# A change to a kernel

A Trainium2 kernel in Tile. Each change is traced through the code before it is run; then its result is given, and at the end why.

## The inputs

From the reference program:

~~~python
kernel_name = 'mk_xattn_ffn_d1_seqx_r4_f78b94'
~~~

The reference program's inputs, by name, type and shape:

~~~text
x: float32 [4, 512, 256]
ctx_1024: float32 [4, 1024, 256]
mask_BxS2_ik0: int32 [4, 1024]
L0_xattn_w_q: float32 [256, 256]
L0_xattn_w_k: float32 [256, 256]
L0_xattn_w_v: float32 [256, 256]
L0_xattn_w_o: float32 [256, 256]
L0_ffn_ln1_weight: float32 [256]
L0_ffn_ln1_bias: float32 [256]
L0_ffn_ln2_weight: float32 [256]
L0_ffn_ln2_bias: float32 [256]
L0_ffn_qkv_weight: float32 [384, 256]
L0_ffn_proj_weight: float32 [256, 256]
L0_ffn_router_weight: float32 [8, 256]
L0_ffn_moe_w1: float32 [8, 256, 512]
L0_ffn_moe_w2: float32 [8, 512, 256]
~~~

## The kernel

This version passes the check below. Parts that the changes do not touch are left out, as marked.

~~~python
from contextlib import ExitStack
import concourse.bass as bass
import concourse.tile as tile
from concourse import mybir
from concourse._compat import with_exitstack
F32 = mybir.dt.float32
I32 = mybir.dt.int32
AF = mybir.ActivationFunctionType
ALU = mybir.AluOpType
AX = mybir.AxisListType
PSUM = bass.MemoryType.PSUM
ENGINE = mybir.EngineType
P = 128
B, S, SK, D = 4, 512, 1024, 256
H, DK, KVH, REP = 16, 16, 4, 4
E, F = 8, 512
NQT = S // P
NKC = SK // P
NC = H // 4
KC = D // P
M = B * NC
EPS = 1e-5
SCALE = 0.25
MASKED = -40000.0
AHEAD = 10
PAIRED = 8 * M - AHEAD
VRING = 12
KRING = 3
# ... lines 29 to 37 stand in the diff
C_ID = C_FOLD + P
C_DEN = C_ID + P
C_SPREAD = C_DEN + NC * H
C_KROWS = C_SPREAD + NC * P
C_QROW = C_KROWS + P
C_MAXROW = C_QROW + P
C_RANK = C_MAXROW + P
C_END = C_RANK + E
class Plan:
# ... lines 47 to 49 left out
    def add(
        self, cost, first, last, f, *args, behind=None, lag=1, also=None, vector=0, slack=0
    ):
        waits = [(n, l) for n, l in ((behind, lag), (also, 1)) if n is not None]
        self.pieces.append([cost, first, last, f, args, waits, None, vector, slack])
        return len(self.pieces) - 1
    def chain(self, first, last, pieces, behind=None, other=()):
        slack = last - first - sum(p[1] for p in pieces)
        at = first
        chain = []
        for n, (cost, lag, vector, f, args) in enumerate(pieces):
            at += lag
            behind = self.add(
                cost,
                at,
                at + max(slack * (n + 1) // len(pieces), 0),
                f,
                *args,
# ... lines 68 to 72 left out
            chain.append(behind)
        return chain
    def spread(self, start, end):
        steps = {T: [] for T in range(start, end)}
        left = sorted(range(len(self.pieces)), key=lambda n: (self.pieces[n][2], n))
        for T in range(start, end):
            rate, total = 0.0, 0.0
            for n in left:
# ... lines 81 to 83 left out
            for n in list(left):
                cost, first, last, f, args, waits, _, vector, _ = self.pieces[n]
                done = [(self.pieces[k][6], lag) for k, lag in waits]
                if first > T or not all(d is not None and d + lag <= T for d, lag in done):
                    continue
                if last > T and cost and taken and taken + cost / 2 > rate:
                    continue
                if last > T and vector and taken_vector + vector > self.VECTOR:
                    continue
                self.pieces[n][6] = T
                left.remove(n)
                taken += cost
                taken_vector += vector
        assert not left, [self.pieces[n] for n in left]
        self.level(start, end)
        for n in sorted(range(len(self.pieces)), key=lambda n: (self.pieces[n][2], n)):
            steps[self.pieces[n][6]].append(tuple(self.pieces[n][3:5]))
        return steps
    @staticmethod
    def length(T, cost, vector):
        if T < 0:
            return 0.1 * (cost + vector)
        own, vectors = (3.3, 2.5) if T < PAIRED else (2.2, 0.0)
        tensor = max(own + cost, 4.0 + 0.2 * cost if T < PAIRED else 0.0)
        late = max(vectors + vector - tensor, 0.0)
        return tensor + 0.7 * late + 0.1 * cost**2 + 0.05 * vector**2
    def level(self, start, end):
        cost, vector = dict.fromkeys(range(start, end), 0.0), dict.fromkeys(range(start, end), 0.0)
        follow = {n: [] for n in range(len(self.pieces))}
        for n, piece in enumerate(self.pieces):
            cost[piece[6]] += piece[0]
            vector[piece[6]] += piece[7]
# ... lines 116 to 121 left out
        while moved:
            moved = False
            for n, piece in enumerate(self.pieces):
                at = piece[6]
# ... lines 126 to 158 left out
):
    nc = tc.nc
    keep = ctx.enter_context(tc.tile_pool(name="keep", bufs=1))
    k2 = ctx.enter_context(tc.tile_pool(name="k2", bufs=2))
    k3 = ctx.enter_context(tc.tile_pool(name="k3", bufs=3))
    psw = ctx.enter_context(tc.tile_pool(name="psw", bufs=4, space=PSUM))
    pss = ctx.enter_context(tc.tile_pool(name="pss", bufs=3, space=PSUM))
    pso = ctx.enter_context(tc.tile_pool(name="pso", bufs=1, space=PSUM))
# ... lines 167 to 173 left out
    xt = keep.tile([P, B, NQT, D], F32, name="xt")
# ... lines 175 to 177 left out
    router_sb = keep.tile([P, KC, E], F32, name="router_sb")
    ln_sb = keep.tile([P, 4, KC], F32, name="ln_sb")
    power = keep.tile([P, 1], F32, name="power")
    shared = keep.tile([P, SHARED], F32, name="shared")
    given = [0]
    def part(n, size):
        at = [given[0] + size * i for i in range(n)]
        given[0] += n * size
        return [shared[:, a : a + size] for a in at]
# ... lines 187 to 192 left out
    [qaug_even] = part(1, NQT * SLOT)
# ... lines 194 to 198 left out
    [rows_a] = part(1, FIRST * ROW)
    qaug_odd = rows_a[:, 0 : NQT * SLOT]
    ks_ring = xTe_ring = part(2, D)
    q1_ring = h_ring = part(2, S)
# ... lines 203 to 206 left out
    def turn(ring):
        n = turns[id(ring)] = turns.get(id(ring), -1) + 1
        return ring[n % len(ring)]
    nc.gpsimd.memset(power, -0.5)
    def power_of(v, n, tag, name):
        r = k2.tile([P, n], F32, tag=f"r{tag}", name=f"r{name}")
        nc.gpsimd.tensor_tensor(r, v, power.to_broadcast([P, n]), ALU.pow)
        return r
    def newton(v, r, n, tag, name):
        s = k2.tile([P, n], F32, tag=f"s{tag}", name=f"s{name}")
        nc.vector.scalar_tensor_tensor(s, v, -0.5, r, ALU.mult, ALU.mult)
        nc.vector.tensor_tensor(s, s, r, ALU.mult)
        nc.vector.scalar_tensor_tensor(r, s, 1.5, r, ALU.add, ALU.mult)
    def statistics(src, n, tag, name):
        st = k2.tile([P, n, 6], F32, tag=f"st{tag}", name=f"st{name}")
        mv = k2.tile([P, n, 2], F32, tag=f"mv{tag}", name=f"mv{name}")
        for i in range(n):
            nc.vector.bn_stats(st[:, i, :], src(i))
            nc.vector.bn_aggr(mv[:, i, :], st[:, i, :])
        return mv
    def transposed(dst, src, name, weight=None):
        ps = bank(name)
        for c in range(KC):
            for i in range(2):
                n = 2 * c + i
                nc.tensor.transpose(
                    ps[:, n * P : (n + 1) * P], src(i)[:, c * P : (c + 1) * P], ident
                )
        if weight is None:
            nc.scalar.copy(dst.rearrange("p c m -> p (c m)"), ps)
        else:
            for c in range(KC):
                nc.scalar.activation(
                    dst[:, c, :],
# ... lines 241 to 243 left out
                    scale=ln_sb[:, weight, c : c + 1],
                )
    def wide(name, tag="wide", bufs=2):
        return k2.tile([P, KC, 2 * P], F32, tag=tag, name=name, bufs=bufs)
    def numbers(name, pattern, base, per_partition=0):
        n = 1
        for _, count in pattern:
            n *= count
        i = k2.tile([P, 64], I32, tag="numbers", name=f"{name}_i", bufs=1)
        nc.gpsimd.iota(i[:, 0:n], pattern=pattern, base=base, channel_multiplier=per_partition)
        f = keep.tile([P, n], F32, name=name)
# ... lines 255 to 267 stand in the diff
        nc.gpsimd.affine_select(
            before, ones, pattern=[[1, P]], compare_op=ALU.is_gt, fill=0.0, base=0, channel_multiplier=-1
        )
# ... lines 271 to 277 stand in the diff
        nc.vector.tensor_tensor(
            earlier,
            rank.unsqueeze(1).to_broadcast([P, E, E]),
            rank.unsqueeze(2).to_broadcast([P, E, E]),
            ALU.is_gt,
        )
    def fill(e):
        filled.append(
            nc.sync.dma_start(
                out=table[e * TOKENS : (e + 1) * TOKENS, :].rearrange("(k p) w -> p k w", p=P),
                in_=named["zeros"].unsqueeze(1).to_broadcast([P, TOKENS // P, ROW]),
            )
        )
    def after(inst, others):
        for o in others:
            tc.add_manual_dep(
                inst.ins,
                o.ins.name,
                mybir.DependencyInfo(mybir.DependencyClass.Sync, mybir.DependencyReason.DATA),
                reason="rows of a table",
            )
    keys, values = {}, {}
    HALF = 2 * H
    def norms_of(b, h):
        n = f"n{b}_{h}"
        mv = statistics(lambda i: xt[:, b, 2 * h + i, :], 2, "n", n)
        v = k2.tile([P, 2, 2], F32, tag="vn", name=f"v{n}")
        nc.vector.tensor_scalar(v[:, 0, :], mv[:, :, 1], EPS, None, ALU.add)
        nc.vector.reciprocal(v[:, 1, :], v[:, 0, :])
        nc.vector.tensor_tensor(v[:, 1, :], v[:, 1, :], mv[:, :, 1], ALU.mult)
        nc.vector.tensor_scalar(v[:, 1, :], v[:, 1, :], EPS, None, ALU.add)
        flat = v.rearrange("p a t -> p (a t)")
        return mv, flat, power_of(flat, 4, "n", n)
    def norms_end(b, h, mv, flat, r):
        n = f"{b}_{h}"
        newton(flat, r, 4, "n", f"n{n}")
        both = k2.tile([P, 2], F32, tag="both", name=f"both{n}")
        back = k2.tile([P, 2], F32, tag="back", name=f"back{n}")
        minus = k2.tile([P, 2], F32, tag="minus2", name=f"minus2{n}")
        nc.vector.tensor_tensor(both, r[:, 0:2], r[:, 2:4], ALU.mult)
        nc.vector.tensor_tensor(back, flat[:, 2:4], r[:, 2:4], ALU.mult)
        nc.vector.scalar_tensor_tensor(minus, mv[:, :, 0], -1.0, both, ALU.mult, ALU.mult)
        return both, back, minus
    late = {}
    def products_of(name, b):
        if b < B - 1:
            return k2.tile([P, B - 1, HALF, DK], F32, tag="pr", name=name, bufs=1)
        return late["pool"].tile([P, B, HALF, DK], F32, tag="prlast", name=name, bufs=2)
    def half(b, h):
        n = f"{b}_{h}"
        last = b == B - 1
        mv, *rest = norms_of(b, h)
        yield "D1.7 G1.1"
        both, back, minus = norms_end(b, h, mv, *rest)
        t0 = 2 * h
        if last:
            yield "D1.1!"
        hn = k2.tile([P, 2, D], F32, tag="hn", name=f"hn{n}")
        for i in range(2):
            src = xt[:, b, t0 + i, :]
            of = slice(i, i + 1)
            if last:
                nc.scalar.activation(
                    hn[:, i, :], src, AF.Identity, bias=minus[:, of], scale=both[:, of]
                )
            else:
                nc.vector.tensor_scalar(
                    hn[:, i, :], src, mv[:, i, 0:1], both[:, of], ALU.subtract, ALU.mult
                )
        yield "A1.2!"
        hT = wide(f"hT{n}")
        transposed(hT, lambda i: hn[:, i, :], f"psh{n}", 0)
        yield "P0.5 A1.1!"
        if h == 0:
            keys[b] = keep.tile([P, NQT, KVH * DK], F32, tag=f"keys{b}", name=f"keys{b}")
            values[b] = keep.tile([P, NQT, KVH * DK], F32, tag=f"values{b}", name=f"values{b}")
        q = k2.tile([P, 2, D], F32, tag="q", name=f"q{n}", bufs=1)
        for i in range(2):
# ... lines 356 to 365 left out
            copy = nc.scalar.copy if last else nc.vector.tensor_copy
# ... lines 367 to 378 left out
        if b == 0:
            yield
            yield
            yield
            at = k2.tile([P, HALF, DK], F32, tag="at", name=f"at{n}", bufs=1)
            nc.gpsimd.tensor_copy(grouped(at), of_batch(values, 0))
            yield
        else:
            def engine(j):
                return nc.vector if b >= 2 and j % 2 else nc.gpsimd
            pr = products_of(f"pr{n}", b)
            for j in range(b + 1):
                engine(j).tensor_tensor(
# ... lines 392 to 394 left out
                    ALU.mult,
                )
            yield "D1.5|G2.4"
            sc = k2.tile([P, B, HALF], F32, tag="sc", name=f"sc{n}")[:, 0 : b + 1, :]
            top = k2.tile([P, HALF], F32, tag="top", name=f"top{n}")
            by_head = sc.rearrange("p j n -> p n j")
            over = [P, b + 1, HALF]
            nc.vector.tensor_reduce(sc, pr[:, 0 : b + 1], AX.X, ALU.add)
            nc.vector.tensor_reduce(top, by_head, AX.X, ALU.max)
            nc.vector.tensor_tensor(sc, sc, top.unsqueeze(1).to_broadcast(over), ALU.subtract)
            if last:
                yield "D3!"
            nc.scalar.activation(sc, sc, AF.Exp, scale=SCALE)
            yield "A2.9"
            nc.vector.tensor_reduce(top, by_head, AX.X, ALU.add)
            nc.vector.reciprocal(top, top)
            nc.vector.tensor_tensor(sc, sc, top.unsqueeze(1).to_broadcast(over), ALU.mult)
            yield "D1"
            at = k2.tile([P, HALF, DK], F32, tag="at", name=f"at{n}", bufs=1)
            pr = products_of(f"pv{n}", b)
            for j in range(b + 1):
                engine(j).tensor_tensor(
                    grouped(pr[:, j] if j or last else at),
# ... lines 418 to 420 left out
                    .unsqueeze(3)
                    .to_broadcast([P, 2 * KVH, REP, DK]),
                    ALU.mult,
                )
            if last:
                yield "D1.5|G2.4"
                nc.vector.tensor_reduce(
                    at.rearrange("p n d -> p (n d)"),
                    pr.rearrange("p j n d -> p (n d) j"),
                    AX.X,
                    ALU.add,
                )
            for j in range(1, 1 if last else b + 1):
                (nc.vector if b == 2 else nc.gpsimd).tensor_tensor(at, at, pr[:, j], ALU.add)
            yield "D2.2!"
        aT = wide(f"aT{n}")
        rows_of = at.rearrange("p (i h) d -> p i (h d)", i=2)
        transposed(aT, lambda i: rows_of[:, i, :], f"psa{n}")
        yield "P0.5 A0.6!"
        h2 = k2.tile([P, 2, D], F32, tag="h2", name=f"h2{n}", bufs=1)
        for i in range(2):
            ps = bank(f"psp{n}_{i}")
# ... lines 443 to 449 left out
                )
            nc.vector.scalar_tensor_tensor(
                h2[:, i, :], hn[:, i, :], back[:, i : i + 1], ps[:, 0:D], ALU.mult, ALU.add
            )
            yield "P0.9 D0.5"
        mv2 = statistics(lambda i: h2[:, i, :], 2, "m", f"m{n}")
        v = k2.tile([P, 2], F32, tag="vm", name=f"vm{n}")
# ... lines 457 to 466 stand in the diff
        for i in range(2):
            nc.vector.tensor_scalar(
                rows[:, i, 0:D], h2[:, i, :], mv2[:, i, 0:1], r[:, i : i + 1], ALU.subtract, ALU.mult
            )
        yield "D1.4!"
        xT = wide(f"xT{n}")
        transposed(xT, lambda i: rows[:, i, :], f"psx{n}", 2)
        yield "P0.5 A1.1!"
# ... lines 475 to 484 left out
        small = [P, 2, E]
        lg = k2.tile(small, F32, tag="lg", name=f"lg{n}")
        m = k2.tile([P, 2, 1], F32, tag="m", name=f"m{n}")
        lgs = ps[:, 0 : 2 * E].rearrange("p (i e) -> p i e", e=E)
        nc.vector.tensor_reduce(m, lgs, AX.X, ALU.max)
        nc.vector.tensor_tensor(lg, lgs, m.to_broadcast(small), ALU.subtract)
        if last:
            yield "P1 D0.4!"
        nc.scalar.activation(lg, lg, AF.Exp)
        yield "A2.8"
        nc.vector.tensor_reduce(m, lg, AX.X, ALU.add)
        nc.vector.reciprocal(m, m)
        nc.vector.tensor_tensor(lg, lg, m.to_broadcast(small), ALU.mult)
        cand = k2.tile(small, F32, tag="cand", name=f"cand{n}")
# ... lines 499 to 520 stand in the diff
        nc.tensor.matmul(ps[:, E : 2 * E], before, chosen[:, 1, :], start=True, stop=False)
        nc.tensor.matmul(ps[:, E : 2 * E], ones, chosen[:, 0, :], start=False, stop=True)
        for i in range(2):
            nc.tensor.matmul(
                ps[:, 2 * E : 3 * E], ones, chosen[:, i, :], start=(i == 0), stop=(i == 1)
            )
        place = k2.tile(small, F32, tag="place", name=f"place{n}")
        nc.vector.tensor_tensor(
            place,
            ps[:, 0 : 2 * E].rearrange("p (i e) -> p i e", e=E),
            base.unsqueeze(1).to_broadcast(small),
            ALU.add,
        )
        nc.vector.tensor_tensor(base, ps[:, 2 * E : 3 * E], base, ALU.add)
        nc.vector.tensor_tensor(
            picks, picks, place.unsqueeze(1).to_broadcast([P, 2, 2, E]), ALU.mult
        )
        pos = k2.tile([P, 2, 2], F32, tag="pos", name=f"pos{n}")
# ... lines 539 to 563 stand in the diff
            out=table,
            out_offset=bass.IndirectOffsetOnAxis(ap=index, axis=0),
            in_=rows,
            in_offset=None,
            bounds_check=E * TOKENS - 1,
            oob_is_err=False,
        )
# ... lines 571 to 617 stand in the diff
            ge,
            n.unsqueeze(2).to_broadcast(over),
# ... lines 620 to 635 stand in the diff
            incl.unsqueeze(1).to_broadcast(over),
# ... lines 637 to 680 stand in the diff
            n = at0 + i
            row = nc.sync.value_load(at[0:1, 0, n : n + 1], min_val=0, max_val=E * TOKENS - P)
            inst = nc.sync.dma_start(out=rows[:, i, :], in_=table[bass.ds(row, P), :])
# ... lines 684 to 699 stand in the diff
            nc.sync.dma_start(
                out=w_sb[:, e * n : (e + 1) * n].rearrange("p (c f) -> p c f", f=width),
                in_=source[e].rearrange("(c p) f -> p c f", p=P),
            )
    tc_order = tc.manual_schedule(engines=ORDERED)
    ctx.enter_context(tc_order)
    on, onT, oraw = {}, {}, {}
    def divide(m):
        b, g = divmod(m, NC)
        if g == 0:
            on[b] = keep.tile([P, NQT, D], F32, tag="on", name=f"on{b}")
        ps = bank(f"psd{m}")
        for t in range(NQT):
# ... lines 713 to 715 left out
        o = ps.rearrange("p (t j d) -> p t j d", t=NQT, d=2 * DK)
        rec = k2.tile([P, NQT, 4], F32, tag="rec", name=f"rec{m}")
        nc.vector.reciprocal(rec, o[:, :, :, DK])
        nc.vector.tensor_tensor(
            on[b][:, :, 4 * g * DK : 4 * (g + 1) * DK].rearrange("p t (j d) -> p t j d", d=DK),
            o[:, :, :, 0:DK],
            rec.unsqueeze(3).to_broadcast([P, NQT, 4, DK]),
            ALU.mult,
        )
    def transpose_o(b, h):
        onT[b, h] = wide(f"onT{b}_{h}", "onT", 1)
        transposed(onT[b, h], lambda i: on[b][:, 2 * h + i, :], f"pso{b}_{h}")
    def project_o(b, t):
        h, i = divmod(t, 2)
        ps = bank(f"psp{b}_{t}")
# ... lines 731 to 738 left out
        nc.vector.tensor_tensor(xt[:, b, t, :], ps[:, 0:D], xt[:, b, t, :], ALU.add)
    halves = {(b, h): half(b, h) for b in range(B) for h in range(2)}
    with ExitStack() as actx:
        a1 = actx.enter_context(tc.tile_pool(name="a1", bufs=1))
        a2 = actx.enter_context(tc.tile_pool(name="a2", bufs=2))
        wk_sb, wq_sb, wv_sb = (w.rearrange("p (c m) -> p c m", c=KC) for w in w_ring)
        mask_sb = xn_all[0 : B * NKC, 0:P].bitcast(I32)
# ... lines 746 to 764 left out
        nc.sync.dma_start(out=xt[:, 0], in_=x[0].rearrange("(t p) d -> p t d", p=P))
# ... lines 766 to 769 left out
        for b in range(1, B):
            nc.sync.dma_start(out=xt[:, b], in_=x[b].rearrange("(t p) d -> p t d", p=P))
# ... lines 772 to 809 left out
        def rotate(engine, dst, src, f):
            a = turn(ra_ring).rearrange("p (h d) -> p h d", d=DK)
            r = turn(rb_ring).rearrange("p (h d) -> p h d", d=DK)
            def over(x):
# ... lines 814 to 837 left out
        def project_k(b, kc):
# ... lines 839 to 852 left out
            spot = spots[kc] if b == 0 else kaug[n % KRING]
# ... lines 854 to 858 left out
        def transpose_k(b, kc):
            ps = bank(f"pskt{b}_{kc}")
            spot = spots[kc] if b == 0 else kaug[(b * NKC + kc) % KRING]
# ... lines 862 to 943 left out
        def maximum(m, c, j):
# ... lines 945 to 948 left out
            rows = slice(32 * j, 32 * j + 32)
# ... lines 950 to 963 left out
        def numerators(m, kc, j, own=True):
            b, g = divmod(m, NC)
            rows = slice(32 * j, 32 * j + 32)
# ... lines 967 to 998 left out
        START, END = -AHEAD, 8 * M + 1
# ... lines 1000 to 1006 left out
        for b in range(B):
            first = 32 * b - 32
            if b:
                turned, projected = [], []
                for kc in range(NKC):
                    p = plan.add(
                        0.86,
                        first + (6 if kc > 3 else 1),
                        first + 4 + 11 * kc // 5,
# ... lines 1016 to 1022 left out
                    projected.append(p)
                    turned.append(
                        plan.add(
                            0.45,
                            first,
                            first + 6 + 11 * kc // 5,
# ... lines 1029 to 1037 left out
                for h in range(2):
                    p = plan.add(0, first + 1, first + 3 + 3 * h, statistics_x, b, h, vector=1.4)
                    p = plan.add(
                        0,
                        first + 4,
                        first + 10 + 3 * h,
# ... lines 1044 to 1051 left out
                    x = p = plan.add(
                        0.45, first, first + 12 + 3 * h, transpose_x, b, h, behind=p, lag=2, also=q
                    )
                    for t in (2 * h, 2 * h + 1):
                        q = p = queries[b] = plan.add(
                            0.86, first, first + 13 + 3 * h + t % 2, project_q, b, t, behind=p
                        )
            v = None
            for kc in range(NKC):
                start = 32 * b - 10 + kc if kc >= 4 else kc if b == 1 else 32 * b - 34 + kc
                start = max(start, START + 1)
                last = min(32 * b + kc - 2, 8 * M - 31)
                v = p = plan.add(0.86, start, last, project_v, b, kc, behind=v, lag=0)
                k = projected[kc] if b else None
                if kc == 3 and b + 1 < B:
                    plan.add(0, start, 32 * b + 2, load_ctx, b + 1, 1, behind=p, lag=0, also=k)
                if kc == 7 and b + 2 < B:
                    plan.add(0, start, 32 * b + 6, load_ctx, b + 2, 0, behind=p, lag=0, also=k)
            if b == B - 1:
                continue
            p = divided[b * NC + NC - 1]
            for h in range(2):
                q = plan.add(0.45, 32 * b + 34, 32 * b + 36 + h, transpose_o, b, h, behind=p)
                for t in (2 * h, 2 * h + 1):
                    p = plan.add(
                        0.86, 32 * b + 35, 32 * b + 38 + h, project_o, b, t, behind=q, vector=0.4
# ... lines 1078 to 1084 stand in the diff
                last = start + (28, 34, 0)[b] if b < 2 else END - 2 + h
                chain = plan.chain(start, last, parts, behind=p, other=chain)
                p = None
            if b == 1:
                lists_due = chain[-1]
        for m in range(M):
            if m:
                plan.add(
# ... lines 1093 to 1098 left out
                    behind=queries.get(m // NC),
# ... lines 1100 to 1104 left out
        for e in range(E):
            plan.add(0, 2 + 5 * e, 2 + 5 * e, fill, e)
        first_list = plan_list(keep, FIRST, "a", False)
# ... lines 1108 to 1110 left out
        p = plan.add(0, 8 * M - 8, END - 2, load_list, "a", FIRST, rows_a, behind=p)
# ... lines 1112 to 1146 left out
        for T, work in enumerate(
            (
                ((project_k, 0, 6),),
                ((transpose_k, 0, 4), (project_k, 0, 7)),
                ((transpose_k, 0, 5),),
                ((transpose_k, 0, 6), (transpose_k, 0, 7), (others_memory,)),
            ),
            START,
        ):
            steps[T][0:0] = [(f, args) for f, *args in work]
        for T in range(START, END):
# ... lines 1158 to 1160 left out
            if m >= M:
                for j in range(4):
                    if n < M:
                        numerators(n, kc, j, own=j < 2)
# ... lines 1165 to 1172 left out
                        maximum(m, c, 2 * i + 1)
                    if n >= 0:
                        numerators(n, kc, 2 * i + 1 - half_)
                if half_ == 0 and T >= 1:
                    products(*divmod(T - 1, 8))
            if m < M and c == 7:
                maxima_done(m)
            for f, args in steps.get(T, ()):
# ... lines 1181 to 1186 stand in the diff
        ps = bank(f"psxe{k}")
        for c in range(KC):
            nc.tensor.transpose(ps[:, c * P : (c + 1) * P], x[:, c * P : (c + 1) * P], ident)
        xT_of[k] = turn(xTe_ring).rearrange("p (c m) -> p c m", c=KC)
        for c in range(KC):
            nc.scalar.activation(
                xT_of[k][:, c, :],
                ps[:, c * P : (c + 1) * P],
                AF.Identity,
                bias=ln_sb[:, 3, c : c + 1],
                scale=ln_sb[:, 2, c : c + 1],
            )
    def expert_up(k, c):
        if c == 0:
            weights_of[k] = nc.tensor.value_load(tiles[k][3], min_val=0, max_val=(E - 1) * KC * F)
            ps_of[k] = pss.tile([P, F], F32, tag="s", name=f"psu{k}")
        nc.tensor.matmul(
            ps_of[k],
# ... lines 1205 to 1209 left out
        if c == KC - 1:
            h_of[k] = turn(h_ring)
            nc.scalar.activation(h_of[k], ps_of[k], AF.Gelu_apprx_tanh)
    def expert_h(k):
# ... lines 1214 to 1216 left out
        nc.scalar.copy(h_of[k], ps)
    def expert_down(k, c):
        if c == 0:
            ps_of[k] = pso.tile([P, 512], F32, tag="av", name=f"psy{k}")[:, 0:D]
        for f in range(2 * c, 2 * c + 2):
            nc.tensor.matmul(
                ps_of[k],
                h_of[k][:, f * P : (f + 1) * P],
                w2_sb[:, bass.ds(weights_of[k] + f * D, D)],
                start=(f == 0),
                stop=(f == F // P - 1),
            )
        if c == 0:
# ... lines 1230 to 1251 stand in the diff
        for h in range(2):
            transpose_o(B - 1, h)
            yield "P0.5 A0.6!"
            for t in (2 * h, 2 * h + 1):
                project_o(B - 1, t)
            yield "P1.7 D0.5!"
            begin(halves[B - 1, h], "c")
    def last_list():
        yield from plan_list(epool, LISTS[2], "c", True)
# ... lines 1261 to 1266 stand in the diff
    def passed(work):
        at = clock["P"]
        for together in work.rstrip("!").split():
            ends = []
            for item in together.split("|"):
                clock[item[0]] = max(clock[item[0]], at) + float(item[1:])
                ends.append(clock[item[0]])
            at = max(ends) + HOP
        return at if work.endswith("!") else at - EARLY
    def begin(work, name=None):
        going[work] = clock["P"], name
    def others():
        for work in list(going):
            while work in going and going[work][0] <= clock["P"]:
                name = going[work][1]
                done = next(work, None)
                if done is None:
                    del going[work]
                    if name == "c" and not any(n == "c" for _, n in going.values()):
                        begin(last_list())
                else:
# ... lines 1288 to 1294 stand in the diff
        (0, expert_x, (), "P0.3 A1"),
    )
    begin(third())
    begin(second())
    others()
    n = 0
    while going or n < len(tiles) + 3:
        if n < len(tiles) or not going:
            for behind, piece, args, work in PIECES:
                k = n - behind
                if not 0 <= k < len(tiles):
                    continue
                piece(k, *args)
                passed(work)
                name, i = tiles[k][0:2]
# ... lines 1310 to 1320 stand in the diff
    inv_freq = (1.0 / 10000.0 ** (np.arange(0, DK, 2, dtype=np.float32) / np.float32(DK))).astype(np.float32)
    angles = np.arange(SK, dtype=np.float32)[:, None] * inv_freq[None, :]
    cos, sin = np.cos(angles).T, np.sin(angles).T
    c[:, C_ID : C_ID + P] = np.eye(P, dtype=np.float32)
    c[:, C_RANK : C_RANK + E] = np.arange(E, 0, -1)
    for j in range(4):
        for d in range(DK):
# ... lines 1328 to 1346 left out
def _laid_out(inputs):
    import numpy as np
    a = {k: np.asarray(v) for k, v in inputs.items()}
    wo = np.zeros((NC, 4, 2 * DK, D), np.float32)
# ... lines 1351 to 1370 left out
def kernel(**inputs):
    import concourse.bacc as bacc
    import numpy as np
    from concourse.bass_utils import run_bass_kernel_spmd
    nc = bacc.Bacc("TRN2", target_bir_lowering=False, num_devices=1)
    arrays, args = {}, []
    for name, a in _laid_out(inputs).items():
        a = np.ascontiguousarray(a)
        arrays[f"in_{name}_dram"] = a
        args.append(
            nc.dram_tensor(
# ... lines 1382 to 1384 left out
    args.append(nc.dram_tensor("out_0_dram", (B, S, D), F32, kind="ExternalOutput").ap())
    with tile.TileContext(nc) as tc:
        kernel_body(tc, *args)
    r = run_bass_kernel_spmd(nc, [arrays], core_ids=[0])
    return r.results[0]["out_0_dram"]
~~~

## The check

Each version is built for the chip and then run in the instruction-level simulator with its race detector on. The run must end, and the outputs must be finite and agree with the reference within bounds. A version can fail by a data race, a semaphore race, a deadlock, NaN or inf, wrong values, a read of memory that it has not written, or a refusal by the build. The simulator fills memory that was never written with NaN and refuses most reads of bytes that still belong to an earlier tile. Tile gives a tile its slot at its first write; tiles of one tag take their slots in the order in which the code first writes them, while other ready work may be reordered; a deadlock over slots is found when the kernel is built.

## Change 1, to the kernel above

~~~diff
--- before.py
+++ after.py
@@ -29,9 +29,9 @@
 ROW = D + E + 1
 TOKENS = B * S
 FAR = 1.0e6
-FIRST, SECOND = 9, 17
+FIRST, SECOND, TILES, EARLY_ALL = 9, 17, 39, 14
 SHARED = 2 * E * KC * F + FIRST * ROW + 2 * D + 2 * S + 3 * D
-LISTS = (FIRST, SECOND - FIRST, 39 - SECOND)
+LISTS = (FIRST, SECOND - FIRST, TILES - SECOND)
 ORDERED = {ENGINE.PE, ENGINE.Activation, ENGINE.DVE, ENGINE.Pool, ENGINE.SP}
 C_ROPE = 0
 C_FOLD = C_ROPE + SK
@@ -255,13 +255,15 @@
         nc.gpsimd.tensor_copy(f, i[:, 0:n])
         return f
     table = tc.dram_tile([E * TOKENS, ROW], F32, name="table")
-    filled, scattered, padded = [], [], []
+    given_rows = tc.dram_tile([2 * TOKENS, D], F32, name="given_rows")
+    filled, scattered, returned = [], [], []
+    gate = keep.tile([P, B, NQT, 2], F32, name="gate")
     named = {}
     def prepare():
-        token = named["token"] = numbers("token", [[P, B * NQT]], 0, 1)
+        named["token"] = numbers("token", [[P, B * NQT]], TOKENS, 1)
         zeros = named["zeros"] = keep.tile([P, ROW], F32, name="zeros")
         nc.gpsimd.memset(zeros, 0.0)
-        nc.gpsimd.tensor_copy(zeros[:, ROW - 1 : ROW], token[:, 0:1])
+        nc.gpsimd.memset(zeros[:, ROW - 1 : ROW], FAR)
         ones = named["ones"] = keep.tile([P, P], F32, name="ones")
         nc.gpsimd.memset(ones, 1.0)
         before = named["before"] = keep.tile([P, P], F32, name="before")
@@ -271,7 +273,6 @@
         base0 = named["base0"] = numbers("base0", [[TOKENS, E]], 0)
         named["count"] = numbers("count", [[1, max(LISTS)]], 0)
         named["full"] = numbers("full", [[P, TOKENS // P]], P)
-        named["pad0"] = numbers("pad0", [[-P, 2], [TOKENS, E]], P - 1, -1)
         base = named["base"] = keep.tile([P, E], F32, name="base")
         nc.gpsimd.tensor_copy(base, base0)
         earlier = named["earlier"] = keep.tile([P, E, E], F32, name="earlier")
@@ -457,10 +458,6 @@
         nc.vector.tensor_scalar(v, mv2[:, :, 1], EPS, None, ALU.add)
         r = power_of(v, 2, "m", f"m{n}")
         nc.gpsimd.tensor_tensor(xt[:, b, t0 : t0 + 2, :], xt[:, b, t0 : t0 + 2, :], h2, ALU.add)
-        nc.sync.dma_start(
-            out=out[b].rearrange("(t p) d -> p t d", p=P)[:, t0 : t0 + 2, :],
-            in_=xt[:, b, t0 : t0 + 2, :],
-        )
         yield "D1.4 G0.7"
         newton(v, r, 2, "m", f"m{n}")
         rows = k2.tile([P, 2, ROW], F32, tag="rows", name=f"rows{n}")
@@ -499,22 +496,23 @@
         left = k2.tile(small, F32, tag="left", name=f"left{n}")
         ranks = rank.unsqueeze(1).to_broadcast(small)
         picks = k2.tile([P, 2, 2, E], F32, tag="picks", name=f"picks{n}")
-        def largest(dst, src):
-            nc.vector.tensor_reduce(m, src, AX.X, ALU.max)
-            nc.vector.tensor_tensor(cand, src, m.to_broadcast(small), ALU.is_equal)
+        def largest(dst, src, k):
+            g = gate[:, b, t0 : t0 + 2, k : k + 1]
+            nc.vector.tensor_reduce(gate[:, b, t0 : t0 + 2, k], src, AX.X, ALU.max)
+            nc.vector.tensor_tensor(cand, src, g.to_broadcast(small), ALU.is_equal)
             nc.vector.tensor_tensor(cand, cand, ranks, ALU.mult)
             nc.vector.tensor_reduce(m, cand, AX.X, ALU.max)
             nc.vector.tensor_tensor(dst, cand, m.to_broadcast(small), ALU.is_equal)
-        largest(picks[:, 0], lg)
+        largest(picks[:, 0], lg, 0)
         yield "D1.7"
         nc.vector.scalar_tensor_tensor(left, picks[:, 0], -2.0, lg, ALU.mult, ALU.add)
-        largest(picks[:, 1], left)
+        largest(picks[:, 1], left, 1)
         chosen = k2.tile(small, F32, tag="chosen", name=f"chosen{n}")
         nc.vector.tensor_tensor(chosen, picks[:, 0], picks[:, 1], ALU.add)
-        nc.vector.tensor_tensor(rows[:, :, D : D + E], lg, chosen, ALU.mult)
+        nc.gpsimd.tensor_copy(rows[:, :, D : D + E], picks[:, 0])
         token = named["token"]
         nc.gpsimd.tensor_copy(rows[:, :, D + E], token[:, NQT * b + t0 : NQT * b + t0 + 2])
-        yield "D1.6 G0.2!"
+        yield "D1.5 G0.4!"
         base, before, ones = named["base"], named["before"], named["ones"]
         ps = bank(f"psr{n}")
         nc.tensor.matmul(ps[:, 0:E], before, chosen[:, 0, :], start=True, stop=True)
@@ -539,25 +537,12 @@
         nc.vector.tensor_reduce(pos, picks, AX.X, ALU.add)
         index = k2.tile([P, 2, 2], I32, tag="index", name=f"index{n}")
         nc.vector.tensor_copy(index, pos)
-        if b == 0 and h == 0:
-            index_of_pads = pads(chosen, place)
         yield "P1.1 D1"
-        if b == 0 and h == 0:
-            for i in range(2):
-                source = products_of(f"padrows{i}", 0)[:, 0].rearrange("p n d -> p (n d)")[:, 0:ROW]
-                nc.gpsimd.memset(source, 0.0)
-                nc.gpsimd.tensor_copy(source[:, ROW - 1 : ROW], token[:, i : i + 1])
-                for e in range(E):
-                    scatter(index_of_pads[:, i, e : e + 1], source, padded, "pads")
-                    if len(padded) == 1:
-                        after(padded[0], filled)
-                    if e % 4 == 3:
-                        yield
         for i in range(2):
             for k in range(2):
                 scatter(index[:, k, i : i + 1], rows[:, i, :], scattered, "rows")
                 if len(scattered) == 1:
-                    after(scattered[0], padded + filled)
+                    after(scattered[0], filled)
             yield "G2.6"
     def scatter(index, rows, group, name):
         inst = nc.gpsimd.indirect_dma_start(
@@ -571,47 +556,16 @@
         tc.declare_no_dep(inst.ins, group=name, reason="each writes rows of its own")
         tc.add_to_no_dep_group(name, inst.ins)
         group.append(inst)
-    def pads(chosen, place):
-        small = [P, 2, E]
-        spot = k2.tile(small, F32, tag="spot", name="spot", bufs=1)
-        big = k2.tile(small, F32, tag="big", name="big", bufs=1)
-        first = k2.tile(small, F32, tag="first", name="first", bufs=1)
-        flat = named["base0"].unsqueeze(1).to_broadcast(small)
-        pad0 = named["pad0"].rearrange("p (i e) -> p i e", e=E)
-        nc.vector.tensor_tensor(first, place, flat, ALU.subtract)
-        nc.vector.tensor_tensor(first, first, pad0, ALU.add)
-        nc.vector.tensor_tensor(spot, first, flat, ALU.is_lt)
-        nc.vector.tensor_tensor(big, spot, chosen, ALU.add)
-        nc.vector.scalar_tensor_tensor(first, big, FAR, first, ALU.mult, ALU.add)
-        index = k2.tile(small, I32, tag="pads", name="pads", bufs=1)
-        nc.vector.tensor_copy(index, first)
-        return index
     PARTS = [
         (0, 1, 1.7), (0, 2, 1.9), (0.45, 1, 0), (1.3, 1, 0.4), (1.3, 1, 0.4), (0, 1, 0), (0, 2, 1.8),
         (0, 1, 0.8), (0, 1, 0), (0.45, 2, 0), (0.86, 1, 0.5), (0.86, 1, 0.5), (0, 1, 1.4),
         (0, 2, 1.3), (0.45, 1, 0), (0.9, 1, 0.4), (0, 1, 1.7), (0, 1, 1.6), (1.1, 1, 1), (0, 1, 0),
         (0, 1, 0),
     ]
-    PADS = [(0, 1, 0), (0, 2, 0), (0, 2, 0), (0, 2, 0)]
-    def cumulated(pool, counts, name):
-        pairs = pool.tile([P, E, E], F32, tag="pairs", name=f"pairs{name}")
-        nc.vector.tensor_tensor(
-            pairs, named["earlier"], counts.unsqueeze(1).to_broadcast([P, E, E]), ALU.mult
-        )
-        excl = pool.tile([P, E], F32, tag="excl", name=f"excl{name}")
-        incl = pool.tile([P, E], F32, tag="incl", name=f"incl{name}")
-        nc.vector.tensor_reduce(excl, pairs, AX.X, ALU.add)
-        nc.vector.tensor_tensor(incl, excl, counts, ALU.add)
-        return excl, incl
     done = keep.tile([P, E], F32, name="done")
     nc.vector.memset(done, 0.0)
     planned = {}
-    def plan_list(pool, T, name, last):
-        base, base0, count = named["base"], named["base0"], named["count"]
-        n = pool.tile([P, E], F32, tag=f"ln{name}", name=f"ln{name}")
-        nc.vector.tensor_tensor(n, base, base0, ALU.subtract)
-        if last:
-            nc.vector.tensor_scalar(n, n, float(P - 1), None, ALU.add)
+    def in_tiles(dst, n, name):
         ge = k2.tile([P, E, TOKENS // P], F32, tag="sc", name=f"ge{name}")
         over = [P, E, TOKENS // P]
         nc.vector.tensor_tensor(
@@ -620,16 +574,39 @@
             named["full"].unsqueeze(1).to_broadcast(over),
             ALU.is_ge,
         )
-        nc.vector.tensor_reduce(n, ge, AX.X, ALU.add)
-        nc.vector.tensor_tensor(n, n, done, ALU.subtract)
-        excl, incl = cumulated(pool, n, name)
-        yield "D1.7"
+        nc.vector.tensor_reduce(dst, ge, AX.X, ALU.add)
+    def rows_so_far(pool, more, name):
+        n = pool.tile([P, E], F32, tag=f"ln{name}", name=f"ln{name}")
+        nc.vector.scalar_tensor_tensor(
+            n, named["base"], more, named["base0"], ALU.add, ALU.subtract
+        )
+        return n
+    def plan_list(pool, T, name, last):
+        base0, count, G = named["base0"], named["count"], 2 * E if last else E
+        n = pool.tile([P, G], F32, tag=f"lh{name}", name=f"lh{name}")
+        if last:
+            start = late["start"]
+            in_tiles(n[:, E:], rows_so_far(pool, P - 1.0, name), name)
+            nc.vector.tensor_tensor(n[:, E:], n[:, E:], start[:, E:], ALU.subtract)
+            nc.vector.tensor_tensor(n[:, 0:E], start[:, E:], start[:, 0:E], ALU.subtract)
+            earlier = late["earlier"]
+        else:
+            start, earlier = done, named["earlier"]
+            in_tiles(n, rows_so_far(pool, 0.0, name), name)
+            nc.vector.tensor_tensor(n, n, done, ALU.subtract)
+        pairs = pool.tile([P, G, G], F32, tag=f"pairs{G}", name=f"pairs{name}")
+        nc.vector.tensor_tensor(pairs, earlier, n.unsqueeze(1).to_broadcast([P, G, G]), ALU.mult)
+        excl = pool.tile([P, G], F32, tag=f"excl{G}", name=f"excl{name}")
+        incl = pool.tile([P, G], F32, tag=f"incl{G}", name=f"incl{name}")
+        nc.vector.tensor_reduce(excl, pairs, AX.X, ALU.add)
+        nc.vector.tensor_tensor(incl, excl, n, ALU.add)
+        yield "D2.2"
         end = pool.tile([P, 1], F32, tag=f"lend{name}", name=f"lend{name}")
-        nc.vector.tensor_scalar(end, incl[:, E - 1 : E], -1.0, None, ALU.add)
+        nc.vector.tensor_scalar(end, incl[:, G - 1 : G], -1.0, None, ALU.add)
         which = pool.tile([P, T], F32, tag=f"which{T}", name=f"which{name}")
         nc.vector.tensor_scalar(which, count[:, 0:T], end, None, ALU.min)
-        past = pool.tile([P, T, E + 1], F32, tag=f"past{T}", name=f"past{name}")
-        over = [P, T, E]
+        past = pool.tile([P, T, G + 1], F32, tag=f"past{T}", name=f"past{name}")
+        over = [P, T, G]
         nc.vector.memset(past[:, :, 0:1], 1.0)
         nc.vector.tensor_tensor(
             past[:, :, 1:],
@@ -637,44 +614,59 @@
             which.unsqueeze(2).to_broadcast(over),
             ALU.is_le,
         )
-        hot = pool.tile([P, T, E], F32, tag=f"hot{T}", name=f"hot{name}")
-        nc.vector.tensor_tensor(hot, past[:, :, 0:E], past[:, :, 1:], ALU.subtract)
-        v = pool.tile([P, E], F32, tag=f"lv{name}", name=f"lv{name}")
-        nc.vector.tensor_tensor(v, done, excl, ALU.subtract)
-        nc.vector.scalar_tensor_tensor(v, v, float(P), base0, ALU.mult, ALU.add)
+        hot = pool.tile([P, T, G], F32, tag=f"hot{T}", name=f"hot{name}")
+        nc.vector.tensor_tensor(hot, past[:, :, 0:G], past[:, :, 1:], ALU.subtract)
+        v = pool.tile([P, G // E, E], F32, tag=f"lv{name}", name=f"lv{name}")
+        flat = v.rearrange("p s e -> p (s e)")
+        nc.vector.tensor_tensor(flat, start, excl, ALU.subtract)
+        nc.vector.scalar_tensor_tensor(
+            v,
+            v,
+            float(P),
+            base0.unsqueeze(1).to_broadcast([P, G // E, E]),
+            ALU.mult,
+            ALU.add,
+        )
         if not last:
             step = pool.tile([P, E], F32, tag=f"lstep{name}", name=f"lstep{name}")
             nc.vector.tensor_scalar(step, excl, -1.0, float(T), ALU.mult, ALU.add)
             nc.vector.tensor_scalar(step, step, 0.0, None, ALU.max)
             nc.vector.tensor_tensor(step, step, n, ALU.min)
             nc.vector.tensor_tensor(done, done, step, ALU.add)
-        yield "D2.2"
+        yield "D2.4"
         sums = pool.tile([P, 2, T], F32, tag=f"sums{T}", name=f"sums{name}")
-        temp = pool.tile([P, T, E], F32, tag=f"temp{T}", name=f"temp{name}")
-        nc.vector.tensor_tensor(temp, hot, v.unsqueeze(1).to_broadcast(over), ALU.mult)
+        temp = pool.tile([P, T, G], F32, tag=f"temp{T}", name=f"temp{name}")
+        nc.vector.tensor_tensor(temp, hot, flat.unsqueeze(1).to_broadcast(over), ALU.mult)
         nc.vector.tensor_reduce(sums[:, 0, :], temp, AX.X, ALU.add)
         nc.vector.scalar_tensor_tensor(
             sums[:, 0, :], which, float(P), sums[:, 0, :], ALU.mult, ALU.add
         )
         nc.vector.tensor_reduce(sums[:, 1, :], past[:, :, 1:], AX.X, ALU.add)
+        if last:
+            nc.vector.scalar_tensor_tensor(
+                sums[:, 1, :], past[:, :, E], -float(E), sums[:, 1, :], ALU.mult, ALU.add
+            )
         nc.vector.tensor_scalar(sums[:, 1, :], sums[:, 1, :], float(KC * F), None, ALU.mult)
         at = pool.tile([P, 2, T], I32, tag=f"list{T}", name=f"list{name}")
         nc.vector.tensor_copy(at, sums)
+        beyond = None
         if last:
-            valid = pool.tile([P, T], F32, tag="valid", name=f"valid{name}")
-            nc.vector.tensor_scalar(valid, count[:, 0:T], end, None, ALU.is_le)
-            nc.vector.tensor_tensor(hot, hot, valid.unsqueeze(2).to_broadcast(over), ALU.mult)
-        planned[name] = hot, at
-        yield "D1.8"
-    tiles, lists, gate, number = [], {}, {}, {}
+            beyond = pool.tile([P, T], F32, tag="beyond", name=f"beyond{name}")
+            nc.vector.tensor_scalar(
+                beyond, count[:, 0:T], end, FAR, ALU.is_gt, ALU.mult
+            )
+            nc.vector.tensor_tensor(hot[:, :, 0:E], hot[:, :, 0:E], hot[:, :, E:], ALU.add)
+        planned[name] = hot[:, :, 0:E], at, beyond
+        yield "D2"
+    tiles, lists, number = [], {}, {}
     def memory_of(name, what, shape, kind):
         return (keep if name == "a" else late["pool"]).tile(
             shape, kind, tag=f"{what}{name}", name=f"{what}{name}"
         )
     def load_list(name, T, memory):
-        hot, at = planned["c" if name == "d" else name]
+        hot, at, beyond = planned["c" if name == "d" else name]
         at0 = FIRST if name == "d" else 0
-        hot = hot[:, at0 : at0 + T, :]
+        of = slice(at0, at0 + T)
         rows = memory.rearrange("p (t w) -> p t w", w=ROW)
         first, end = {"a": (0, 16), "b": (16, 24), "c": (24, 32), "d": (0, 0)}[name]
         for i in range(T):
@@ -684,16 +676,22 @@
             if i == 0:
                 after(inst, scattered[first:end])
             tiles.append((name, i, rows[:, i, :], at[0:1, 1, n : n + 1]))
-        gate[name] = memory_of(name, "gate", [P, T, 1], F32)
         number[name] = memory_of(name, "number", [P, T, 1], I32)
-        lists[name] = rows, hot
+        lists[name] = rows, hot[:, of, :], None if beyond is None else beyond[:, of]
     def gates(name, i0, i1):
-        rows, hot = lists[name]
+        rows, hot, beyond = lists[name]
         of = slice(i0, i1)
-        g8 = k2.tile([P, 9, E], F32, tag="g8", name=f"g8{name}{i0}", bufs=1)[:, 0 : i1 - i0, :]
+        T = i1 - i0
+        g8 = k2.tile([P, LISTS[2] - FIRST, E], F32, tag="g8", name=f"g8{name}{i0}", bufs=1)[:, 0:T, :]
+        to = k2.tile([P, LISTS[2] - FIRST], F32, tag="to", name=f"to{name}{i0}", bufs=1)[:, 0:T]
         nc.vector.tensor_tensor(g8, rows[:, of, D : D + E], hot[:, of, :], ALU.mult)
-        nc.vector.tensor_reduce(gate[name][:, of, 0], g8, AX.X, ALU.add)
-        nc.vector.tensor_copy(number[name][:, of, 0], rows[:, of, D + E])
+        nc.vector.tensor_reduce(to, g8, AX.X, ALU.add)
+        nc.vector.scalar_tensor_tensor(
+            to, to, -float(TOKENS), rows[:, of, D + E], ALU.mult, ALU.add
+        )
+        if beyond is not None:
+            nc.vector.tensor_tensor(to, to, beyond[:, of], ALU.add)
+        nc.vector.tensor_copy(number[name][:, of, 0], to)
     def load_weights(e):
         n = KC * F
         for w_sb, source, width in ((w1_sb, moe_w1, F), (w2_sb, moe_w2, D)):
@@ -1078,7 +1076,7 @@
                     )
             for h in range(2):
                 start = 32 * b + (40 if b < 2 else 38) + 4 * h
-                parts = PARTS[:-2] + PADS + PARTS[-2:] if b + h == 0 else PARTS
+                parts = PARTS
                 if b == 2:
                     parts = parts[: -1 - 5 * h]
                 parts = [(cost, lag, vector, next, (halves[b, h], None)) for cost, lag, vector in parts]
@@ -1181,6 +1179,18 @@
                 f(*args)
     epool = ctx.enter_context(tc.tile_pool(name="experts", bufs=1))
     late["pool"] = epool
+    earlier = late["earlier"] = epool.tile([P, 2 * E, 2 * E], F32, name="earlier2")
+    nc.gpsimd.memset(earlier, 1.0)
+    nc.gpsimd.affine_select(
+        earlier,
+        earlier,
+        pattern=[[1, 2 * E], [-1, 2 * E]],
+        compare_op=ALU.is_gt,
+        fill=0.0,
+        base=0,
+        channel_multiplier=0,
+    )
+    start = late["start"] = epool.tile([P, 2 * E], F32, name="start")
     xT_of, weights_of, h_of, ps_of = {}, {}, {}, {}
     def expert_x(k):
         x = tiles[k][2]
@@ -1230,22 +1240,51 @@
             return
         name, i, _, _ = tiles[k]
         y = turn(y_ring)
-        nc.scalar.activation(y, ps_of[k], AF.Copy, scale=gate[name][:, i, :])
-        nc.gpsimd.indirect_dma_start(
-            out=out.rearrange("b s d -> (b s) d"),
+        nc.scalar.copy(y, ps_of[k])
+        inst = nc.gpsimd.indirect_dma_start(
+            out=given_rows,
             out_offset=bass.IndirectOffsetOnAxis(ap=number[name][:, i, :], axis=0),
             in_=y,
             in_offset=None,
-            bounds_check=TOKENS - 1,
-            oob_is_err=True,
-            compute_op=ALU.add,
-        )
-    ENDS = {"a": (FIRST,), "b": (LISTS[1],), "c": (2, FIRST), "d": (5, LISTS[2] - FIRST)}
+            bounds_check=2 * TOKENS - 1,
+            oob_is_err=False,
+        )
+        tc.declare_no_dep(inst.ins, group="results", reason="each writes rows of its own")
+        tc.add_to_no_dep_group("results", inst.ins)
+        returned.append(inst)
+    def final(b):
+        y = epool.tile([P, 2, NQT, D], F32, tag="prlast", name=f"y{b}", bufs=2)
+        for h in range(2):
+            of = slice(2 * h, 2 * h + 2)
+            for k in range(2):
+                row = k * TOKENS + b * S + 2 * h * P
+                inst = nc.sync.dma_start(
+                    out=y[:, k, of, :],
+                    in_=given_rows[row : row + 2 * P, :].rearrange("(t p) d -> p t d", p=P),
+                )
+                if h + k == 0:
+                    after(inst, {0: returned[0:early], B - 1: returned[early:]}.get(b, ()))
+        yield "G4"
+        for h in range(2):
+            of = slice(2 * h, 2 * h + 2)
+            for t in (2 * h, 2 * h + 1):
+                for k, dst, add in ((0, y[:, 0, t, :], xt[:, b, t, :]), (1, y[:, 1, t, :], y[:, 0, t, :])):
+                    nc.vector.scalar_tensor_tensor(
+                        dst, y[:, k, t, :], gate[:, b, t, k : k + 1], add, ALU.mult, ALU.add
+                    )
+            nc.sync.dma_start(
+                out=out[b].rearrange("(t p) d -> p t d", p=P)[:, of, :], in_=y[:, 1, of, :]
+            )
+            yield "D1.9"
+    early = SECOND + EARLY_ALL
+    ENDS = {"a": (FIRST,), "b": (LISTS[1],), "c": (2, FIRST), "d": (LISTS[2] - FIRST,)}
     def second():
         yield from halves[2, 0]
         yield from halves[2, 1]
         yield from plan_list(epool, LISTS[1], "b", False)
         load_list("b", LISTS[1], epool.tile([P, LISTS[1] * ROW], F32, name="rows_b"))
+        in_tiles(start[:, E:], rows_so_far(epool, P - 1.0, "till"), "till")
+        nc.vector.tensor_copy(start[:, 0:E], done)
     def third():
         divide(M - 1)
         yield "A0.7 P0.5 D0.8!"
@@ -1261,6 +1300,9 @@
         load_list("c", FIRST, rows_a)
         rest = LISTS[2] - FIRST
         load_list("d", rest, epool.tile([P, rest * ROW], F32, name="rows_d"))
+    def finals():
+        for b in range(B - 1):
+            yield from final(b)
     clock = dict.fromkeys("PADG", 0.0)
     HOP, EARLY = 0.15, 2.5
     going = {}
@@ -1288,7 +1330,7 @@
                     going[work] = passed(done), name
     PIECES = (
         (3, expert_down, (0,), "P0.9"),
-        (3, expert_down, (1,), "P0.9 A0.5 G1.6"),
+        (3, expert_down, (1,), "P0.9 A0.5 G1.2"),
         (2, expert_h, (), "P0.5 A0.6"),
         (1, expert_up, (0,), "P0.9"),
         (1, expert_up, (1,), "P0.9 A0.65"),
@@ -1310,11 +1352,15 @@
                 starts = (0,) + ENDS[name]
                 if piece is expert_x and i in starts:
                     gates(name, i, starts[starts.index(i) + 1])
+                if piece is expert_down and args == (1,) and len(returned) == early:
+                    begin(finals())
                 others()
             n += 1
         else:
             clock["P"] = min(at for at, _ in going.values())
             others()
+    for _ in final(B - 1):
+        pass
 def _constants():
     import numpy as np
     c = np.zeros((P, C_END), np.float32)
~~~

### Trace

1. The hunks, in order.
 - Constants: `TILES, EARLY_ALL = 39, 14`; `LISTS[2]` stays 22.
 - DRAM tile `given_rows` [4096, 256], SBUF `gate` [P, 4, 4, 2], list `returned`; token base becomes TOKENS; the last column of `zeros` becomes FAR; `pad0` goes.
 - `half`: the store of xt to `out` goes; `largest` writes `gate`; rows carry `picks[:, 0]`; the pad scatters and their yields go.
 - `pads`, `PADS` and `cumulated` go; `in_tiles` and `rows_so_far` are new; `plan_list` handles G = 8 or 16 groups.
 - `load_list`/`gates`: destination numbers `to` replace gate values; `beyond` is added.
 - `parts = PARTS`; `earlier2` and `start` in epool.
 - `expert_down` scatters plain rows to `given_rows`; `final`, `finals`, `early` = 31, `ENDS`; the till count in `second`; the loop starts `finals`.

2. Removed pads. The old loop yielded at e = 3 and 7 for two values of i, so four yields, and PADS held four pieces. Both go together, so the 21 pieces stay aligned with the generator. The wait `after(padded[0], filled)` went with the pad scatters, and `after(scattered[0], padded + filled)` became `after(scattered[0], filled)`. Later scatters sit behind that one on the Pool queue, so they issue after its wait.

3. Row destinations. `token` is 2048 + 128*t + p. In `gates`, g8 is the row's first-pick one-hot times the tile's expert, and `to` = sum * -2048 + token column. For t = 0, p = 5: first pick gives 5, second pick gives 2053. The last token gives 2047 or 4095, within `bounds_check` 4095. A padding row has zeros and FAR, so index 1000000, skipped under `oob_is_err=False`. With `beyond` it is 2000000, still a good int32. The float values are below 2^24, hence exact. Each of the 4096 (token, pick) rows then has one writer, provided each real tile appears once.

4. Gate values. `largest(picks[:, 0], lg, 0)` reduces into `gate[:, b, t0:t0+2, 0]`, shape [P, 2]. The second call runs on lg - 2*pick, whose maximum is the second probability. These are the values that `lg * chosen` carried before. `final` reads `gate[:, b, t, k:k+1]` as a [P, 1] scalar; all 32 columns are written by the eight halves. `picks` is later multiplied in place on VectorE after the Pool copy of `picks[:, 0]`; the two touch a tracked tile, so the write waits.

5. Last list. `earlier2` keeps 1 where g - g' > 0, so `excl` sums smaller groups, as the rank form did. With `start[:, 0:8]` = done and `start[:, 8:]` = ceil at the till point, n[0:8] is their difference and n[8:16] is final ceil minus till. `hot` is past[g] - past[g+1]; an empty group repeats incl and gives 0. The weight index counts incl <= which, a group number 0..15, and `past[:, :, E]` is 1 exactly for groups 8 and up, so 8 is subtracted. First trip: which = 0 falls in the first nonempty group, row (start - excl)*128 + base0 + 0. Past the end, `which` repeats end, and `beyond` makes FAR. For a non-last list G = 8, `v` is [P, 1, 8] and `flat` [P, 8], which agrees with `done` and `excl`.

6. Do 39 and 14 suffice? Batches 0..2 make 3072 rows; floors sum to at least (3072 - 1016)/128 = 16.06, so 17 full tiles exist for lists a and b. Ceilings sum to at most (3072 + 1016)/128 = 31.9, so 31, and 31 - 17 = 14. Overall (4096 + 1016)/128 = 39.9 gives 39. So after 31 results every row of batches 0..2 is out, if `base` at the till point excludes batch 3.

7. Does it? `second` evaluates the till count after plan b, while `third` runs beside it. Working the host clock: third's first yield moves P to 1.35. `second` has the last scatter of half (2,0), then six pieces of (2,1), then the list; a rough estimate puts the till count near P = 16. Half (3,0) begins only after divide, transpose and projection, near P = 10, then needs statistics, `"D1.1!"`, `"A1.2!"`, `"P0.5 A1.1!"`, projections, scores and router before its `base` update, well beyond 25. The order holds with a wide margin. The same count settles tag "sc": `ge` for till is emitted before sc of (3,0) and (3,1), so it does not stand between two live holders.

8. Reading `given_rows`. `final(0)`'s first load gets `after(..., returned[0:31])`. Is `final(1)` unguarded? SP issues in order, and its loads follow the load whose sequencer wait covers those 31 completions. The DMA queue does not order completion, but the wait is on semaphores, which the Trainium skill gives as the ordering that counts. `final(3)` adds returned[31:39], and the first 31 were already waited for. Results 31 to 38 name only batch 3 rows or FAR, so they are disjoint from the reads of batches 0..2. SP's blocking is harmless: `load_list` d was emitted earlier and the results need only earlier work.

9. Tag "prlast". y is 2*4*256 = 2048 floats, and the products 4*32*16 = 2048 floats, so two slots of one size. `finals` starts at result 31, after list c existed and hence after the halves ended. y2 takes the slot of y0, whose last reader is its store, already issued on SP. No cycle appears. `final` multiplies with both inputs starting at partition 0.

10. `gates`: g8 has 13 rows; ENDS d is (13,), b is 8, c is 2 and 9. Each slice fits. The ScalarE copy of PSUM into y is legal, and the indirect DMA runs from Pool. xt keeps its own buffer and is now read late; nothing printed rewrites it after the Pool add.

11. Space. keep and k2 change by a few hundred bytes. epool grows by about 4 to 5 KiB (earlier2 1 KiB, pairs16 1 KiB, wider past, hot and temp at 704 bytes each), after a1 and a2 close. The total cannot be formed from the printed lines.

12. Forecast. The riskiest new access is the load of `given_rows` in `final(0)` while eight more results are to come; the bound 17 + 14 = 31 with `after(inst, returned[0:early])` closes it. No fault was found; the remaining doubt is epool space and the overlap tracking of `given_rows`. A pass is expected.

Verdict before the run: it passes the check (chance of passing: 80 in 100).

### Result

The version passed the check.

## Why change 1 passed

A near version deadlocked:

~~~text
DeadlockException: Deadlock detected!
Tile y2_8730 (needed by I-8731, InstDMACopy from kernel.py::1261) is waiting for a slot of tag 'prlast' of pool 'experts' (bufs=2); all of that tag's slots are held by y0_8720, y1_8725.
If the tiles on a line above must be live at the same time, raise bufs= for their tag or give some of them another tag.
  line 1430, in kernel: with tile.TileContext(nc) as tc:
~~~

From that version to this one:

~~~diff
--- before.py
+++ after.py
@@ -1301,4 +1301,7 @@
         rest = LISTS[2] - FIRST
         load_list("d", rest, epool.tile([P, rest * ROW], F32, name="rows_d"))
+    def finals():
+        for b in range(B - 1):
+            yield from final(b)
     clock = dict.fromkeys("PADG", 0.0)
     HOP, EARLY = 0.15, 2.5
@@ -1351,6 +1354,5 @@
                     gates(name, i, starts[starts.index(i) + 1])
                 if piece is expert_down and args == (1,) and len(returned) == early:
-                    for b in range(B - 1):
-                        begin(final(b))
+                    begin(finals())
                 others()
             n += 1
~~~

The change could most easily have broken in `final`, where `y` is drawn with `tag="prlast"` and `bufs=2` although batches 0 to 2 need three such tiles. `finals()` keeps it right: `yield from final(b)` lets y0 be loaded, added and stored before y1 begins, so both stores of y0 stand on the SP queue ahead of y2's first load.

The near version ran `begin(final(b))` for each b. One `others()` call then advances all three. Each emits its loads and yields `"G4"`, whose return time is at least P + 4 + 0.15 - 2.5 = P + 1.65, so none resumes at once. SP, listed in `ORDERED`, thus gets the loads of y0, y1 and y2 before any store. The message agrees: y2, needed by an `InstDMACopy`, waits while y0 and y1 hold all slots of `prlast`. The stores that would free them are emitted on SP after that `yield`, so they stand behind that load; this comes from the code, since the message names the tiles, not the stores.

The rule is that a tile takes a slot at its first write and, when all of that tag's slots are held, needs an earlier holder released. It comes from the message and the stated build rules, with the queue order from the code. The build stopped, so nothing reached a chip.

`final(B - 1)` starts only after `going` is empty, so y3 has y1's slot.

The trace in hindsight. Step 9 decided it: "y2 takes the slot of y0, whose last reader is its store, already issued on SP". That is the very order whose loss deadlocked the near version, though the step does not quote the single `yield from` generator that makes it so, and step 12 ranks the `given_rows` load as riskier. Recounted, 17 + 14 = 31, the 13 rows of g8 and the 2048 floats of each `prlast` tile agree with the code. The values "near P = 16" and "well beyond 25" in step 7 are estimates, the second resting partly on left-out yields; the printed yields put the till count later, near P = 22, still ahead of the `base` update of half (3,0). The pass settles the open doubts about epool space and the overlap tracking of `given_rows` for the checker; no chip run is shown.

To carry over. When generators that draw tiles of one tag load in one step and store in a later one, on a queue kept in program order, count how many can load before the first stores. More than `bufs` of them is a deadlock at build, and running them one after another avoids it.
